# A change to a kernel

A Trainium2 kernel in raw Bass. Each change is traced through the code before it is run; then its result is given, and at the end why.

## The inputs

From the reference program:

~~~python
kernel_name = 'mk_prb_d2_jaxref_r8_3b51f5'
~~~

The reference program's inputs, by name, type and shape:

~~~text
L0_attn_x: float32 [1, 2048, 128]
L0_attn_gamma: float32 [128]
L0_attn_w_q: float32 [128, 1024]
L0_attn_w_kv: float32 [128, 2048]
L0_attn_null_kv: float32 [16, 4, 64]
L0_attn_q_scale: float32 [64]
L0_attn_k_scale: float32 [64]
L0_attn_w_out: float32 [1024, 128]
L0_ffn_ln_g: float32 [128]
L0_ffn_ln_b: float32 [128]
L0_ffn_Wr: float32 [128, 7]
L0_ffn_W1: float32 [7, 128, 512]
L0_ffn_W3: float32 [7, 128, 512]
L0_ffn_W2: float32 [7, 512, 128]
L0_ffn_W1s: float32 [128, 512]
L0_ffn_W3s: float32 [128, 512]
L0_ffn_W2s: float32 [512, 128]
L1_attn_W_q: float32 [128, 128]
L1_attn_b_q: float32 [128]
L1_attn_W_k: float32 [128, 128]
L1_attn_b_k: float32 [128]
L1_attn_W_v: float32 [128, 128]
L1_attn_b_v: float32 [128]
L1_attn_W_o: float32 [128, 128]
L1_attn_b_o: float32 [128]
L1_ffn_Wg: float32 [128, 8]
L1_ffn_W1: float32 [8, 128, 512]
L1_ffn_b1: float32 [8, 512]
L1_ffn_W2: float32 [8, 512, 128]
L1_ffn_b2: float32 [8, 128]
~~~

## The kernel

This version passes the check below. Parts that the changes do not touch are left out, as marked.

~~~python
from contextlib import ExitStack
import numpy as np
import concourse.bass as bass
from concourse import mybir
ALU = mybir.AluOpType
ACT = mybir.ActivationFunctionType
F32 = mybir.dt.float32
F16 = mybir.dt.float16
BF16 = mybir.dt.bfloat16
AX_X = mybir.AxisListType.X
P = 128
D = 128
T = 2048
NT = T // P
QW = 512
NQB = T // QW
TPQ = QW // P
# ... lines 18 to 24 left out
H0 = 16
DH0 = 64
PAIRS = H0 // 2
# ... lines 28 to 38 left out
def flat(ap):
    return ap.rearrange("o a b -> (o a) b")
def chain(eng, sem):
    count = [0]
    def link(ins):
        count[0] += 1
        ins.then_inc(sem, 1)
        eng.wait_ge(sem, count[0])
    return link
BLOCKS0 = [(-1, -1)] + [(qb, kb) for qb in range(NQB) for kb in range(TPQ * qb + TPQ)]
NB0 = len(BLOCKS0)
REAL0 = NB0 - 1
# ... lines 51 to 53 left out
        end, at, n = NULLS + P * (qt + 1), 0, 0
# ... lines 55 to 91 left out
def prepare(nc, mem, layer, dram):
    routed = E - 1 if layer == 0 else E
    capacity = CAP0 if layer == 0 else CAP1
    with ExitStack() as ctx:
        def sb(name, shape, dt=F32):
            return ctx.enter_context(nc.sbuf_tensor(f"{name}_{layer}", shape, dt))
        def sem(name):
            return ctx.enter_context(nc.semaphore(f"{name}_{layer}"))
        xn = sb("xn", [P, NT, D])
        cen = sb("cen", [P, NT, D])
        sq = sb("sq", [P, NT, D])
# ... lines 103 to 115 left out
        before = sb("before", [P, 2 * NT, E])
# ... lines 117 to 119 left out
        turned = [ctx.enter_context(nc.psum_tensor(f"turned{n}_{layer}", [P, QW], F32)) for n in range(NQB)]
        ps_log = ctx.enter_context(nc.psum_tensor(f"ps_log_{layer}", [P, NT, 32], F32))
# ... lines 122 to 125 left out
        step = sem("step")
# ... lines 127 to 174 left out
        def _(dve):
# ... lines 176 to 277 left out
            else:
# ... lines 279 to 283 left out
                for n in range(NQB):
                    dve.wait_ge(bias_ready, n + 1)
                    acc = mem.acc[:, TPQ * n:TPQ * n + TPQ, :].rearrange("p t d -> p (t d)")
# ... lines 287 to 311 left out
        def _(pe):
# ... lines 313 to 315 left out
            for t in range(NT):
                at = P * (t % TPQ)
# ... lines 318 to 321 left out
            for t in range(NT):
                pe.wait_ge(hT_ready, t // TPQ + 1)
                last = pe.matmul(ps_log[:, t, 0:routed], mem.hT[:, P * t:P * t + P], w_router[:, 0:routed],
# ... lines 325 to 337 left out
def experts(nc, mem, layer, dram):
    with ExitStack() as ctx:
        def sb(name, shape, dt=F32):
            return ctx.enter_context(nc.sbuf_tensor(f"f_{name}_{layer}", shape, dt))
        def sem(name):
            return ctx.enter_context(nc.semaphore(f"f_{name}_{layer}"))
        def banks(name, n):
            return [ctx.enter_context(nc.psum_tensor(f"f_{name}{k}_{layer}", [P, QW], F32)) for k in range(n)]
# ... lines 346 to 363 left out
        added = sem("added")
# ... lines 365 to 386 left out
        def _(pe):
            def up(k, q, f, unit):
                if unit is not None:
                    pe.wait_ge(hidden_ready, unit)
                bank = f % 2
                rows = slice(P * f, P * f + P)
                cols = slice(QW * q, QW * q + QW)
                mm = pe.matmul(ps_a[bank][:, :], w1[k][:, rows], mem.hT[:, cols], start=True, stop=True)
                if gated:
                    mm = pe.matmul(ps_b[bank][:, :], w3[k][:, rows], mem.hT[:, cols], start=True, stop=True)
                mm.then_inc(up_done, 1)
            def down(k, q, ready, free):
                pe.wait_ge(hidden_ready, ready)
                pe.wait_ge(added, free)
                for j in range(TPQ):
                    for f in range(FC):
                        mm = pe.matmul(ps_y[q % 2][:, P * j:P * j + P], hidden[:, q % 2, f, P * j:P * j + P],
                                       w2[k][:, f, :], start=(f == 0), stop=(f == FC - 1))
                mm.then_inc(down_done, 1)
# ... lines 406 to 432 left out
        def _(dve):
            def add_up(k, q, done, at):
                dve.wait_ge(down_done, done)
                for j in range(TPQ):
                    t = TPQ * q + j
                    ins = dve.scalar_tensor_tensor(out=mem.acc[:, t, :], in0=ps_y[q % 2][:, P * j:P * j + P],
                                                   scalar=gate[:, k, t:t + 1], in1=mem.acc[:, t, :],
                                                   op0=ALU.mult, op1=ALU.add)
                ins.then_inc(added, 1)
            dve.memset(gate[:, :, :], 0.0).then_inc(added, 1)
            with dve.Fori(0, E // 2) as i:
                for k in range(2):
                    dve.wait_ge(added, i * (2 * NQB) + NQB * k + 1)
                    dve.tensor_copy(gate[:, k, :].unsqueeze(2), mem.gates[:, :, bass.ds(2 * i + k, 1)]).then_inc(gate_ready, 1)
                    dve.wait_ge(gate_ready, i * 2 + k + 1)
                    for q in range(NQB):
                        for f in range(FC):
                            n = UPS * k + FC * q + f
                            if gated:
                                dve.wait_ge(act_done, i * (2 * UPS) + n + 1)
                                dve.tensor_tensor(hidden[:, q % 2, f, :], act_out[:, f % 2, :], ps_b[f % 2][:, :],
                                                  ALU.mult).then_inc(hidden_ready, 1)
                            if f == FC - 1 and q > 0:
                                add_up(k, q - 1, i * (2 * NQB) + NQB * k + q, None)
                    add_up(k, NQB - 1, i * (2 * NQB) + NQB * (k + 1), None)
SLOT_HEAD = 8
MAX_AT = spread(range(NC0), SLOT_HEAD, 33, NB0)
# ... lines 460 to 466 stand in the diff
        if x == 0 and more:
# ... lines 468 to 475 stand in the diff
    for part in range(x + 1):
        for units in misc_units(part, more):
            for kind, _ in units:
# ... lines 479 to 489 stand in the diff
        def sb(name, shape, dt=F32):
            return ctx.enter_context(nc.sbuf_tensor(f"a0_{name}", shape, dt))
        def sem(name):
            return ctx.enter_context(nc.semaphore(f"a0_{name}"))
# ... lines 494 to 500 stand in the diff
        ssm = sb("ssm", [P, NT * 4])
        rnorm = sb("rnorm", [P, NT * 4])
        q_hi = sb("q_hi", [P, T], F16)
        q_lo = sb("q_lo", [P, T], F16)
        k_hi = sb("k_hi", [P, T], F16)
        k_lo = sb("k_lo", [P, T], F16)
        q_both = [sb(f"q_both{x}", [P, T], F16) for x in range(2)]
        k_both = [sb(f"k_both{x}", [P, T], F16) for x in range(2)]
# ... lines 509 to 521 stand in the diff
        neg_max = sb("neg_max", [P, NT], F16)
        max_row = sb("max_row", [NT, P], F16)
        scratch = nc.dram_tensor("max_rows", (2, NT, P), F16).ap()
        ps_st = banks("ps_st", 2)
        ps_ot = banks("ps_ot", 2)
        ps_mx = banks("ps_mx", 2)
        ps_misc = banks("ps_misc", 2)
        w_loaded = sem("w_loaded")
        wo_loaded = sem("wo_loaded")
        zeroed = sem("zeroed")
        rows_loaded = sem("rows_loaded")
        head_loaded = [sem(f"head_loaded{x}") for x in range(2)]
        v_copied = sem("v_copied")
        st_full = sem("st_full")
        exp_done = sem("exp_done")
        pv_done = sem("pv_done")
        ot_read = sem("ot_read")
# ... lines 539 to 542 left out
        misc_full = sem("misc_full")
        misc_done = sem("misc_done")
        row_stored = sem("row_stored")
        row_loaded = sem("row_loaded")
        sq_done = sem("sq_done")
        ss_done = sem("ss_done")
        ssm_ready = sem("ssm_ready")
# ... lines 550 to 556 stand in the diff
                units = misc_units(x, more)
                for b in range(NB0):
                    yield x, b, BLOCKS0[b], (MAX_AT[b] if x == 0 or more else []), units[b]
        @block.sync
        def _(sp):
            def load_head(x, h):
                half = slice(DH0 * x, DH0 * x + DH0)
                low, high = slice(0, DH0), slice(DH0, P)
                done = head_loaded[x]
                sp.dma_start(k_ext[x][low, NULLS:KW], k_hi[half, :]).then_inc(done, 16)
                sp.dma_start(q_max[x][low, :], q_hi[half, :]).then_inc(done, 16)
                sp.dma_start(k_both[x][low, :], k_hi[half, :]).then_inc(done, 16)
                sp.dma_start(k_both[x][high, :], k_lo[half, :]).then_inc(done, 16)
                sp.dma_start(q_both[x][low, :], q_hi[half, :]).then_inc(done, 16)
                sp.dma_start(q_both[x][high, :], q_hi[half, :]).then_inc(done, 16)
                sp.dma_start(q_rest[x][low, :], q_lo[half, :]).then_inc(done, 16)
                sp.dma_start(q_max[x][ROW_POS:ROW_POS + 1, :], dram["slope_rows"][bass.ds(h, 1), :, :]
                             .rearrange("h t o -> h (t o)")).then_inc(done, 16)
# ... lines 575 to 581 stand in the diff
                sp.wait_ge(row_stored, 16 * n + 16)
                sp.dma_start(q_rest[x][ROW_ONE:ROW_ONE + 1, :],
                             scratch[x:x + 1, :, :].rearrange("o t p -> o (t p)")).then_inc(row_loaded, 16)
            def step(i, more):
                if more:
                    sp.wait_ge(misc_full, MISC_FIRST + i * MISC_PER)
# ... lines 588 to 594 stand in the diff
                    load_head(0, 2 * i + 2)
                    turn_row(0, 2 * i + 2, MISC_FIRST + i * MISC_PER + turn_done(1, more))
# ... lines 597 to 609 stand in the diff
            turn_row(0, 0, MISC_FIRST)
            with sp.Fori(0, PAIRS - 1) as i:
                step(i, True)
            step(PAIRS - 1, False)
        @block.tensor
        def _(pe):
            def transpose(c, bank):
                at = P * (c // NQB)
                for j in range(TPQ):
                    mm = pe.transpose(ps_misc[bank][:, P * j:P * j + P], raw[:, TPQ * (c % NQB) + j, at:at + P],
                                      mem.ident[:, :])
                mm.then_inc(misc_full, 1)
            def unit(kind, n, free, bank, turns, pairs):
                if free is not None:
                    pe.wait_ge(misc_done, free)
                if kind == "proj":
                    if n == 0:
                        pe.wait_ge(w_loaded, 16 * pairs + 16)
                    pe.matmul(ps_misc[bank][:, 0:3 * P], mem.yaT[:, P * n:P * n + P], w_qkv[:, :],
                              start=True, stop=True).then_inc(misc_full, 1)
                elif kind == "trans":
                    pe.wait_ge(qn_done, pairs * NQB + n % NQB + 1)
                    transpose(n, bank)
                elif kind == "turn":
# ... lines 634 to 647 stand in the diff
                qt, _, a, z = CHUNKS0[c]
                if free is not None:
                    pe.wait_ge(mx_done, free)
                bank = ps_mx[c % 2]
                diag = z == NULLS + P * (qt + 1)
                mm = pe.matmul(bank[:, 0:z - a], q_max[x][:, P * qt:P * qt + P], k_ext[x][:, a:z],
                               start=True, stop=not diag)
                if diag:
                    mm = pe.matmul(bank[:, z - a - P:z - a], mem.ident_b[:, :], mem.mask_qb[:, :],
                                   start=False, stop=True)
                mm.then_inc(mx_full, 1)
            def scores(x, b):
                qb, kb = BLOCKS0[b]
                bank = ps_st[(NB0 * x + b) % 2]
                if b == 0:
                    for q in range(NQB):
                        cols = slice(QW * q, QW * q + QW)
                        rows = slice(32 * q, 32 * q + 32)
                        pe.matmul(bank[rows, :], null_k[x][:, 0:32], q_both[x][:, cols], start=True, stop=False)
                        mm = pe.matmul(bank[rows, :], null_k[x][:, 32:64], q_rest[x][:, cols], start=False, stop=True)
                else:
                    c0 = max(P * (kb - TPQ * qb), 0)
                    cols = slice(QW * qb + c0, QW * qb + QW)
                    keys = slice(P * kb, P * kb + P)
                    diag = kb >= TPQ * qb
                    pe.matmul(bank[:, c0:QW], k_both[x][:, keys], q_both[x][:, cols], start=True, stop=False)
                    mm = pe.matmul(bank[:, c0:QW], k_ext[x][:, NULLS + P * kb:NULLS + P * kb + P], q_rest[x][:, cols],
                                   start=False, stop=not diag)
                    if diag:
                        mm = pe.matmul(bank[:, c0:c0 + P], mem.ident_b[:, :], mem.mask_kb[:, P:2 * P],
# ... lines 678 to 698 stand in the diff
                before = None
                for x, b, _, maxes, units in steps(more):
                    if b == 0:
                        pe.wait_ge(head_loaded[x], i * (16 * HEAD_LOADS) + 16 * HEAD_LOADS)
                        pe.wait_ge(v_copied, 2 * i + x + 1)
                        pe.wait_ge(row_loaded, i * 32 + 16 * x + 16)
                    if NB0 * x + b >= 2:
                        pe.wait_ge(exp_done, i * (2 * NB0) + NB0 * x + b - 1)
                    scores(x, b)
                    for c in maxes:
                        if c == 0:
                            pe.wait_ge(head_loaded[1 - x], (i + x) * (16 * HEAD_LOADS) + 16 * HEAD_LOADS)
                        chunk(1 - x, c, NC0 + i * (2 * NC0) + chunks - 1)
                        chunks += 1
# ... lines 713 to 728 stand in the diff
            for c in range(NC0):
                chunk(0, c, c - 1 if c >= 2 else None)
            unit("turn", 0, PROJECT - 1, PROJECT % 2, 0, 0)
            with pe.Fori(0, PAIRS - 1) as i:
                step(i, True)
            step(PAIRS - 1, False)
        @block.scalar
        def _(act):
            def high(c, full, bank, pairs):
                cols = slice(QW * (c % NQB), QW * (c % NQB) + QW)
                act.wait_ge(misc_full, full)
                if pairs is not None:
                    act.wait_ge(head_loaded[1], pairs)
                k = c // NQB
                dst = (q_hi, k_hi)[k]
# ... lines 744 to 750 stand in the diff
                    if (x, b) == (0, 3):
                        act.wait_ge(misc_done, MISC_FIRST + i * MISC_PER)
                        copy_values(1)
                    if (x, b) == (1, 6) and more:
                        act.wait_ge(pv_done, i * (2 * REAL0) + REAL0)
                        act.wait_ge(misc_done, MISC_FIRST + i * MISC_PER + PROJECT)
                        copy_values(0)
                    act.wait_ge(st_full, i * (2 * NB0) + NB0 * x + b + 1)
                    bank = ps_st[(NB0 * x + b) % 2]
                    if b == 0:
                        act.activation(null_p[x][:, :], bank[:, :], ACT.Exp, bias=table[x][:, 16:17]).then_inc(exp_done, 1)
                    else:
# ... lines 763 to 811 stand in the diff
                ps = ps_misc[bank]
                dve.wait_ge(misc_full, full)
                if kind == "proj":
                    if n == 0 and pairs is not None:
                        dve.wait_ge(v_copied, 2 * pairs)
                    dve.tensor_copy(raw[:, n, :], ps[:, 0:3 * P]).then_inc(misc_done, 1)
                elif kind == "trans":
                    cols = slice(QW * (n % NQB), QW * (n % NQB) + QW)
                    k = n // NQB
                    hi, lo = ((q_hi, q_lo), (k_hi, k_lo))[k]
                    dve.wait_ge(hi_done, (0 if pairs is None else pairs * (2 * NQB)) + n + 1)
                    dve.scalar_tensor_tensor(out=lo[:, cols], in0=ps[:, :], scalar=mem.scales[:, k:k + 1],
                                             in1=hi[:, cols], op0=ALU.mult, op1=ALU.subtract).then_inc(misc_done, 1)
                elif kind == "turn":
# ... lines 826 to 841 stand in the diff
                dve.reduce_max(maxima[:, qt, n:n + 1], ps_mx[c % 2][:, 0:z - a], AX_X).then_inc(mx_done, 1)
            def finish_max(x, all_done, turns):
                dve.wait_ge(mx_done, all_done)
# ... lines 845 to 863 stand in the diff
                        chunk(c, NC0 + i * (2 * NC0) + chunks)
                        if c == NC0 - 1:
                            finish_max(1 - x, NC0 + i * (2 * NC0) + chunks, 2 * i + 1 + x)
# ... lines 867 to 883 stand in the diff
                unit("proj", t, t + 1, t % 2, None, None)
            for g in range(NQB):
                sums(g, 0)
            for c in range(2 * NQB):
                unit("trans", c, NT + c + 1, (NT + c) % 2, None, None)
# ... lines 889 to 892 left out
            unit("turn", 0, PROJECT + 1, PROJECT % 2, None, None)
            with dve.Fori(0, PAIRS - 1) as i:
                step(i, True)
            step(PAIRS - 1, False)
# ... lines 897 to 906 left out
        for s, (qb, m) in enumerate(SLOTS1):
# ... lines 908 to 913 left out
    for units in units1(more):
# ... lines 915 to 921 left out
def project1(nc, mem, dram, parts, values_all):
    with ExitStack() as ctx:
        def sb(name, shape, dt=F32):
            return ctx.enter_context(nc.sbuf_tensor(f"p1_{name}", shape, dt))
        def sem(name):
            return ctx.enter_context(nc.semaphore(f"p1_{name}"))
# ... lines 928 to 930 left out
        raw = sb("raw", [P, NT, 3 * P])
# ... lines 932 to 936 left out
        part = sb("part", [P, 2, PARTS, NT, P], BF16)
        part_t = sb("part_t", [P, 2, T], BF16)
        ps = [ctx.enter_context(nc.psum_tensor(f"p1_ps{k}", [P, QW], F32)) for k in range(2)]
        ps_t = [ctx.enter_context(nc.psum_tensor(f"p1_pt{k}", [P, 2 * QW], BF16)) for k in range(4)]
        loaded = sem("loaded")
        projected = sem("projected")
        step = sem("step")
# ... lines 944 to 961 left out
        def _(pe):
# ... lines 963 to 968 left out
            for n in range(2 * PARTS):
                pe.wait_ge(parts_ready, n + 1)
                for half in range(2):
# ... lines 972 to 974 left out
                    for j in range(NT // 2):
                        mm = pe.transpose(ps_t[u % 4][:, P * j:P * j + P],
# ... lines 977 to 997 left out
        def _(dve):
# ... lines 999 to 1004 left out
            for k in range(2):
# ... lines 1006 to 1015 left out
                for n in range(PARTS):
                    ins = dve.tensor_copy(part[:, k, n, :, :], turned[:, :, :])
# ... lines 1018 to 1027 left out
def attend1(nc, mem, dram, parts, values_all):
    with ExitStack() as ctx:
        def sb(name, shape, dt=F32):
            return ctx.enter_context(nc.sbuf_tensor(f"a1_{name}", shape, dt))
        def sem(name):
            return ctx.enter_context(nc.semaphore(f"a1_{name}"))
        qs = [[sb(f"qs{x}{a}", [P, T], BF16) for a in range(2)] for x in range(2)]
        ks = [[sb(f"ks{x}{a}", [P, T], BF16) for a in range(2)] for x in range(2)]
        values = [sb(f"values{x}", [P, NT, 2, 32]) for x in range(2)]
        w_out = [sb(f"w_out{x}", [P, D]) for x in range(2)]
        select = sb("select", [P, P])
        prob = sb("prob", [P, 2, 2, 2, QW])
        sums = sb("sums", [P, 2, QW])
        rden = sb("rden", [P, QW])
        out_t = sb("out_t", [P, QW])
# ... lines 1043 to 1048 left out
        ps_ot = ctx.enter_context(nc.psum_tensor("a1_ot", [P, QW], F32))
        ps_mx = [ctx.enter_context(nc.psum_tensor(f"a1_mx{k}", [P, QW], F32)) for k in range(2)]
        ps_misc = ctx.enter_context(nc.psum_tensor("a1_misc", [P, QW], F32))
        zeroed = sem("zeroed")
# ... lines 1053 to 1056 left out
        exp_done = sem("exp_done")
        pv_done = sem("pv_done")
        ot_read = sem("ot_read")
# ... lines 1060 to 1063 left out
        misc_full = sem("misc_full")
        misc_done = sem("misc_done")
        den_step = sem("den_step")
# ... lines 1067 to 1099 left out
            def step(i, more):
                turn_row(1, 2 * i + 1, 1 + i * MISC_PER1 + before1("turn", 1 - 1, 0, more))
                if more:
                    sp.wait_ge(pv_done, i * (2 * NS1) + NS1)
                    load_group(0, 2 * i + 2)
                    sp.wait_ge(misc_done, 1 + i * MISC_PER1 + before1("out", 0, NQB - 1, more))
                    load_out(0, 2 * i + 2)
                    turn_row(0, 2 * i + 2, 1 + i * MISC_PER1 + before1("turn", 1, 0, more))
                    sp.wait_ge(pv_done, i * (2 * NS1) + 2 * NS1)
                    load_group(1, 2 * i + 3)
                    sp.wait_ge(misc_done, 1 + i * MISC_PER1 + MISC_PER1)
                    load_out(1, 2 * i + 3)
# ... lines 1112 to 1161 left out
            def weighted(i, n, x, s):
                qb, m = SLOTS1[s]
                c0 = max(P * (2 * m - TPQ * qb), 0)
                pe.wait_ge(exp_done, i * (4 * NS1) + 2 * n + 2)
                if m == 0 and NQB * x + qb >= 1:
                    pe.wait_ge(ot_read, i * (2 * NQB) + NQB * x + qb)
                for a in range(2):
                    for k in range(2):
                        rows = slice(64 * a + 32 * k, 64 * a + 32 * k + 32)
                        mm = pe.matmul(ps_ot[rows, c0:QW], values[x][:, 2 * m + k, a, :], prob[:, n % 2, a, k, c0:QW],
                                       start=(m == 0), stop=(m == TPQ * (qb + 1) // 2 - 1))
                mm.then_inc(pv_done, 1)
# ... lines 1174 to 1221 left out
        def _(act):
            def step(i):
                for n in range(2 * NS1):
                    s = n % NS1
                    qb, m = SLOTS1[s]
                    c0 = max(P * (2 * m - TPQ * qb), 0)
                    for a in range(2):
                        act.wait_ge(st_full, i * (4 * NS1) + 2 * n + a + 1)
                        if n >= 2:
                            act.wait_ge(pv_done, i * (2 * NS1) + n - 1)
                        act.activation(prob[:, n % 2, a, :, c0:QW], ps_st[a][:, :, c0:QW], ACT.Exp,
                                       scale=SCALE1).then_inc(exp_done, 1)
# ... lines 1234 to 1236 left out
        def _(dve):
# ... lines 1238 to 1251 left out
            def step(i, more):
                done = 0
                chunks = 0
                ends = {upto1(x, qb) - 1: (x, qb) for x in range(2) for qb in range(NQB)}
                for n, x, s, maxes, units in slots(more):
# ... lines 1257 to 1262 left out
                    for kind, gx, qb in units:
                        full = 1 + i * MISC_PER1 + done + 1
# ... lines 1265 to 1272 left out
                        else:
                            dve.wait_ge(misc_full, full)
                            acc = mem.acc[:, TPQ * qb:TPQ * qb + TPQ, :].rearrange("p t d -> p (t d)")
# ... lines 1276 to 1301 left out
def build(nc, dram, out, phases="0af1AFs"):
    mem = Memory()
    with ExitStack() as ctx:
        def sb(name, shape, dt=F32):
            return ctx.enter_context(nc.sbuf_tensor(name, shape, dt))
        mem.acc = sb("acc", [P, NT, D])
        mem.y = sb("y", [P, NT, D])
        mem.hT = sb("hT", [P, T])
        mem.yaT = sb("yaT", [P, T])
        mem.gates = sb("gates", [P, NT, E])
        mem.ident = sb("ident_f", [P, P])
        mem.ident_b = sb("ident_b", [P, P], BF16)
        mem.ident_h = sb("ident_h", [P, P], F16)
        mem.mask_q = sb("mask_qf", [P, P])
        mem.mask_k = sb("mask_kf", [P, 2 * P])
        mem.mask_qb = sb("mask_qb", [P, P], BF16)
        mem.mask_kb = sb("mask_kb", [P, 2 * P], BF16)
        mem.lower = sb("lower_f", [P, P])
        mem.lower_b = sb("lower_b", [P, P], BF16)
        mem.ones_b = sb("ones_b", [P, P], BF16)
        mem.minus_half = sb("minus_half", [P, 4 * NT])
        mem.scales = sb("scales_s", [P, 2])
        mem.null_ops = sb("null_ops", [P, H0, 66], F16)
# ... lines 1325 to 1378 left out
def laid_out(v):
    w = {"x": v["L0_attn_x"].reshape(T, D)}
    w["vecs"] = np.stack([v["L0_attn_gamma"], v["L0_ffn_ln_g"], v["L0_ffn_ln_b"]], 1)
    w["scales"] = np.stack([np.tile(v["L0_attn_q_scale"], 2), np.tile(v["L0_attn_k_scale"], 2)], 1)
    nkv = v["L0_attn_null_kv"].reshape(H0, NULLS, 2, DH0)
    w["null_k"] = nkv[:, :, 0].reshape(H0 * NULLS, DH0)
    nv = np.zeros((H0, P, DH0), np.float32)
    for q in range(NQB):
        nv[:, 32 * q:32 * q + NULLS] = nkv[:, :, 1]
    w["null_v"] = nv
# ... lines 1389 to 1395 stand in the diff
    w["w3_0"] = np.concatenate([v["L0_ffn_W3"], v["L0_ffn_W3s"][None]])
    w2 = np.concatenate([v["L0_ffn_W2"], v["L0_ffn_W2s"][None]])
    w["w2_0"] = w2.reshape(E, FC, P, D).transpose(0, 2, 1, 3).reshape(E, P, FC * D)
    w["w1_1"] = v["L1_ffn_W1"]
    w["w2_1"] = v["L1_ffn_W2"].reshape(E, FC, P, D).transpose(0, 2, 1, 3).reshape(E, P, FC * D)
    w["b1_1"] = v["L1_ffn_b1"].reshape(E, FC, P).transpose(0, 2, 1)
    b2 = np.zeros((NT, E, NT, D), np.float32)
    for t in range(NT):
        b2[t, :, t] = v["L1_ffn_b2"]
    w["b2_1"] = b2.reshape(P, NT * D)
    def turned(m):
        return m.reshape(H1, DH1 // 2, 2, -1).transpose(2, 0, 1, 3).reshape(D, -1)
    w["w_qkv1"] = np.concatenate([turned(v["L1_attn_W_q"]).T, turned(v["L1_attn_W_k"]).T, v["L1_attn_W_v"].T], 1)
    w["b_qkv1"] = np.concatenate([turned(v["L1_attn_b_q"])[:, 0], turned(v["L1_attn_b_k"])[:, 0], v["L1_attn_b_v"]])[None]
# ... lines 1410 to 1418 left out
    arrays, dram = {}, {}
# ... lines 1420 to 1423 left out
        dram[name] = nc.dram_tensor(f"in_{name}", a.shape, mybir.dt.from_np(a.dtype), kind="ExternalInput").ap()
# ... lines 1425 to 1428 left out
~~~

## The check

Each version is built for the chip and then run in the instruction-level simulator with its race detector on. The run must end, and the outputs must be finite and agree with the reference within bounds. A version can fail by a data race, a semaphore race, a deadlock, NaN or inf, wrong values, a read of memory that it has not written, or a refusal by the build. The simulator fills memory that was never written with NaN and refuses most reads of bytes that still belong to an earlier tile. The race detector takes semaphore waits and drains, with what follows from them, as order. Queue order serves between TensorE's matmuls and transposes, except in the row-tile case below; on another engine it does not order a compute instruction's write after an earlier compute instruction's read, whatever the distance. It also counts as data races, when nothing orders them, two engines on one PSUM bank and 32-partition quadrant, reads included; two matmuls from different row tiles of one tiling mode into one bank and quadrant; and two Pool instructions in which different Q7 cores both read or both write the same 16 partitions, the cores being counted from each operand's start partition. A wait on an engine's compute instruction covers its earlier compute instructions. Most reads of SBUF or PSUM bytes last written under another tensor's name are refused, padding included.

## Change 1, to the kernel above

~~~diff
--- before.py
+++ after.py
@@ -460,7 +460,12 @@
 TURN_AT = 35
 PROJ_AT = spread(range(NT), SLOT_HEAD, 23, NB0)
 TRANS_AT = spread(range(2 * NQB), 28, TURN_AT, NB0)
-OUT_AT = {8: 0, 16: 1, 28: 2}
+OUT_AT = {9: 0, 17: 1, 29: 2}
+OUT_LATE = 4
+SQUARE_AT, POWER_AT, NORM_AT = ({first + TPQ * g: g for g in range(NQB)} for first in (12, 15, 17))
+TAKE_AT = {divmod(NB0 * x + sum(TPQ * q + TPQ for q in range(qb + 1)) + 3, NB0): (x, qb)
+           for x in range(2) for qb in range(NQB)}
+NPROB = 8
 def misc_units(x, more):
     out = [[] for _ in range(NB0)]
     for b in range(NB0):
@@ -468,8 +473,10 @@
             out[b] += [("proj", t) for t in PROJ_AT[b]] + [("trans", c) for c in TRANS_AT[b]]
         if b == TURN_AT and (x == 0 or more):
             out[b].append(("turn", 0))
-        if x == 1 and b in OUT_AT:
-            out[b].append(("out", OUT_AT[b]))
+        if b in OUT_AT:
+            out[b] += [("den", (x, OUT_AT[b])), ("out", (x, OUT_AT[b]))]
+        if x == 1 and b == OUT_LATE:
+            out[b] += [("den", (0, NQB - 1)), ("out", (0, NQB - 1))]
     return out
 def turn_done(x, more):
     done = 0
@@ -479,11 +486,26 @@
                 done += 1
                 if part == x and kind == "turn":
                     return done
+def den_done(x, qb, more):
+    done = 0
+    for part in range(2):
+        for units in misc_units(part, more):
+            for kind, n in units:
+                done += 1
+                if (kind, n) == ("den", (x, qb)):
+                    return done
+def proj_done(g):
+    done = 0
+    for units in misc_units(0, True):
+        for kind, n in units:
+            done += 1
+            if (kind, n) == ("proj", TPQ * g + TPQ - 1):
+                return done
 def upto(x, qb):
     return REAL0 * x + sum(TPQ * q + TPQ for q in range(qb + 1))
 PROJECT = NT + 2 * NQB
 MISC_FIRST = PROJECT + 1
-MISC_PER = PROJECT + 2 + NQB
+MISC_PER = PROJECT + 2 + 4 * NQB
 HEAD_LOADS = 12
 def attention0(nc, mem, dram):
     with ExitStack() as ctx:
@@ -494,7 +516,7 @@
         def banks(name, n):
             return [ctx.enter_context(nc.psum_tensor(f"a0_{name}{k}", [P, QW], F32)) for k in range(n)]
         w_qkv = sb("w_qkv", [P, 3 * P])
-        w_out = sb("w_out", [P, D])
+        w_out = sb("w_out", [P, 2, D])
         raw = sb("raw", [P, NT, 3 * P])
         sq = sb("sq", [P, 2, TPQ, 2 * P])
         ssq = sb("ssq", [P, NT * 4])
@@ -509,13 +531,16 @@
         q_rest = [sb(f"q_rest{x}", [P, T], F16) for x in range(2)]
         q_max = [sb(f"q_max{x}", [P, T], F16) for x in range(2)]
         k_ext = [sb(f"k_ext{x}", [P, KW], F16) for x in range(2)]
-        values = [sb(f"values{x}", [P, NT, P]) for x in range(2)]
+        values = [sb(f"values{x}", [P, NT, DH0]) for x in range(2)]
         null_k = [sb(f"null_k{x}", [P, 64], F16) for x in range(2)]
-        null_v = [sb(f"null_v{x}", [P, P]) for x in range(2)]
+        null_v = [sb(f"null_v{x}", [P, DH0]) for x in range(2)]
         table = [sb(f"table{x}", [P, 17 + NT]) for x in range(2)]
-        prob = sb("prob", [P, 4, QW])
+        prob = sb("prob", [P, NPROB, QW])
+        prob_sum = sb("prob_sum", [P, NQB, QW])
+        ones_col = sb("ones_col", [P, 1])
+        null_ones = sb("null_ones", [P, DH0])
         null_p = [sb(f"null_p{x}", [P, QW]) for x in range(2)]
-        rden = sb("rden", [P, QW])
+        rden = sb("rden", [P, NT])
         out_t = sb("out_t", [P, T])
         maxima = sb("maxima", [P, NT, MAXCH])
         max_all = sb("max_all", [P, NT])
@@ -550,7 +575,7 @@
         rn_ready = sem("rn_ready")
         qn_done = sem("qn_done")
         hi_done = sem("hi_done")
-        den_step = sem("den_step")
+        added = sem("added")
         block = ctx.enter_context(nc.Block())
         def steps(more):
             for x in range(2):
@@ -575,7 +600,7 @@
                 sp.dma_start(table[x][:, :], flat(dram["head_table"][bass.ds(h, 1), :, :])).then_inc(done, 16)
                 sp.dma_start(null_k[x][:, :].unsqueeze(1), mem.null_ops[:, bass.ds(h, 1), 0:64]).then_inc(done, 16)
                 sp.dma_start(k_ext[x][:, 0:NULLS].unsqueeze(1), mem.null_ops[:, bass.ds(h, 1), 64:66]).then_inc(done, 16)
-                sp.dma_start(null_v[x][:, DH0 * x:DH0 * x + DH0], flat(dram["null_v"][bass.ds(h, 1), :, :])).then_inc(done, 16)
+                sp.dma_start(null_v[x][:, :], flat(dram["null_v"][bass.ds(h, 1), :, :])).then_inc(done, 16)
             def turn_row(x, n, done):
                 sp.wait_ge(misc_done, done)
                 sp.dma_start(scratch[x, :, :], max_row[:, :]).then_inc(row_stored, 16)
@@ -588,7 +613,7 @@
                     sp.dma_start(w_qkv[:, :], flat(dram["w_qkv"][bass.ds(i + 1, 1), :, :])).then_inc(w_loaded, 16)
                 else:
                     sp.wait_ge(misc_full, MISC_FIRST + i * MISC_PER)
-                sp.dma_start(w_out[:, :], flat(dram["w_out"][bass.ds(i, 1), :, :])).then_inc(wo_loaded, 16)
+                sp.dma_start(w_out[:, :, :], dram["w_out"][bass.ds(2 * i, 2), :, :].rearrange("x p d -> p x d")).then_inc(wo_loaded, 16)
                 turn_row(1, 2 * i + 1, MISC_FIRST + i * MISC_PER + turn_done(0, more))
                 if more:
                     sp.wait_ge(pv_done, i * (2 * REAL0) + REAL0)
@@ -597,13 +622,12 @@
                     sp.wait_ge(pv_done, i * (2 * REAL0) + 2 * REAL0)
                     load_head(1, 2 * i + 3)
             sp.dma_start(w_qkv[:, :], dram["w_qkv"][0]).then_inc(w_loaded, 16)
-            sp.wait_ge(zeroed, 8)
+            sp.dma_start(null_ones[:, :], dram["null_ones"]).then_inc(rows_loaded, 16)
+            sp.wait_ge(zeroed, 7)
             for x in range(2):
                 for n, row in enumerate((ROW_ONE, ROW_POS)):
                     sp.dma_start(k_ext[x][row:row + 1, :], dram["key_rows"][n:n + 1, :]).then_inc(rows_loaded, 16)
-                ones_at = DH0 * (1 - x)
-                sp.dma_start(null_v[x][:, ones_at:ones_at + DH0], dram["null_ones"]).then_inc(rows_loaded, 16)
-            sp.wait_ge(rows_loaded, 16 * 6)
+            sp.wait_ge(rows_loaded, 16 * 5)
             sp.wait_ge(misc_done, PROJECT)
             load_head(0, 0)
             load_head(1, 1)
@@ -634,14 +658,24 @@
                     pe.wait_ge(max_step, 2 * turns + 2)
                     pe.transpose(ps_misc[bank][:, :].bitcast(F16)[0:NT, 0:P], neg_max[:, :],
                                  mem.ident_h[:, :]).then_inc(misc_full, 1)
-            def output(i, qb, bank, free):
+            def sums(i, x, qb, bank, free):
                 pe.wait_ge(misc_done, free)
-                pe.wait_ge(ot_read, i * (2 * NQB) + NQB + qb + 1)
-                if qb == 0:
+                pe.wait_ge(added, i * (2 * REAL0) + upto(x, qb))
+                null = slice(32 * qb, 32 * qb + 32)
+                for j in range(TPQ):
+                    tile = slice(P * j, P * j + P)
+                    pe.matmul(ps_misc[bank][:, j:j + 1], prob_sum[:, qb, tile], ones_col[:, :], start=True, stop=False)
+                    mm = pe.matmul(ps_misc[bank][:, j:j + 1], null_p[x][null, tile], null_ones[null, 0:1],
+                                   start=False, stop=True)
+                mm.then_inc(misc_full, 1)
+            def output(i, x, qb, bank, free):
+                pe.wait_ge(misc_done, free)
+                pe.wait_ge(ot_read, i * (2 * NQB) + NQB * x + qb + 1)
+                if (x, qb) == (0, 0):
                     pe.wait_ge(wo_loaded, 16 * i + 16)
                 for j in range(TPQ):
                     at = QW * qb + P * j
-                    mm = pe.matmul(ps_misc[bank][:, P * j:P * j + P], out_t[:, at:at + P], w_out[:, :],
+                    mm = pe.matmul(ps_misc[bank][:, P * j:P * j + P], out_t[:, at:at + P], w_out[:, x, :],
                                    start=True, stop=True)
                 mm.then_inc(misc_full, 1)
             def chunk(x, c, free):
@@ -678,21 +712,21 @@
                                        start=False, stop=True)
                 mm.then_inc(st_full, 1)
             def weighted(i, x, b):
-                if b == 0:
-                    return
                 qb, kb = BLOCKS0[b]
                 bank = ps_ot[qb % 2]
-                n = REAL0 * x + b - 1
                 pe.wait_ge(exp_done, i * (2 * NB0) + NB0 * x + b + 1)
-                if kb == 0:
+                if kb == 1:
                     if NQB * x + qb >= 2:
                         pe.wait_ge(ot_read, i * (2 * NQB) + NQB * x + qb - 1)
                     rows = slice(32 * qb, 32 * qb + 32)
-                    pe.matmul(bank[:, :], null_v[x][rows, :], null_p[x][rows, :], start=True, stop=False)
-                c0 = max(P * (kb - TPQ * qb), 0)
+                    pe.matmul(bank[0:DH0, :], null_v[x][rows, :], null_p[x][rows, :], start=True, stop=False)
                 last = kb == TPQ * qb + TPQ - 1
-                mm = pe.matmul(bank[:, c0:QW], values[x][:, kb, :], prob[:, n % 4, c0:QW], start=False, stop=last)
-                mm.then_inc(pv_done, 1)
+                for back, half in ((1, slice(DH0, P)), (0, slice(0, DH0))):
+                    c0 = max(P * (kb - back - TPQ * qb), 0)
+                    n = REAL0 * x + b - 1 - back
+                    mm = pe.matmul(bank[half, c0:QW], values[x][:, kb - back, :], prob[:, n % NPROB, c0:QW],
+                                   start=kb - back == 0, stop=last)
+                mm.then_inc(pv_done, 2)
             def step(i, more):
                 done = 0
                 chunks = 0
@@ -713,16 +747,20 @@
                     for kind, n in units:
                         free = MISC_FIRST + i * MISC_PER + done - 1
                         bank = (MISC_FIRST + done) % 2
-                        if kind == "out":
-                            output(i, n, bank, free)
+                        if kind == "den":
+                            sums(i, *n, bank, free)
+                        elif kind == "out":
+                            output(i, *n, bank, free)
                         else:
                             unit(kind, n, free, bank, 2 * i + 1 + x, i + 1)
                         done += 1
-                    if before is not None:
-                        weighted(i, *before)
-                    before = (x, b)
+                    if b % 2 == 0:
+                        if before is not None:
+                            weighted(i, *before)
+                        before = (x, b) if b > 0 else None
                 weighted(i, *before)
-                output(i, NQB - 1, (MISC_FIRST + done) % 2, MISC_FIRST + i * MISC_PER + done - 1)
+                sums(i, 1, NQB - 1, (MISC_FIRST + done) % 2, MISC_FIRST + i * MISC_PER + done - 1)
+                output(i, 1, NQB - 1, (MISC_FIRST + done + 1) % 2, MISC_FIRST + i * MISC_PER + done)
             for u, (kind, n) in enumerate([("proj", t) for t in range(NT)] + [("trans", c) for c in range(2 * NQB)]):
                 unit(kind, n, u - 1 if u >= 2 else None, u % 2, 0, 0)
             pe.wait_ge(head_loaded[0], 16 * HEAD_LOADS)
@@ -744,7 +782,12 @@
                 act.activation(dst[:, cols], ps_misc[bank][:, :], ACT.Copy, scale=mem.scales[:, k:k + 1]).then_inc(hi_done, 1)
             def copy_values(x):
                 at = 2 * P + DH0 * x
-                act.activation(values[x][:, :, DH0 * x:DH0 * x + DH0], raw[:, :, at:at + DH0], ACT.Copy).then_inc(v_copied, 1)
+                act.activation(values[x][:, :, :], raw[:, :, at:at + DH0], ACT.Copy).then_inc(v_copied, 1)
+            def squares(pairs, g, projected):
+                if g >= 2:
+                    act.wait_ge(ss_done, pairs * NQB + g - 1)
+                act.wait_ge(misc_done, projected)
+                act.activation(sq[:, g % 2, :, :], raw[:, TPQ * g:TPQ * g + TPQ, 0:2 * P], ACT.Square).then_inc(sq_done, 1)
             def step(i, more):
                 done = 0
                 for x, b, (qb, kb), _, units in steps(more):
@@ -763,49 +806,79 @@
                         n = REAL0 * x + b - 1
                         c0 = max(P * (kb - TPQ * qb), 0)
                         at = kb - TPQ * qb + TPQ * (NQB - 1)
-                        if n >= 4:
-                            act.wait_ge(pv_done, i * (2 * REAL0) + n - 3)
-                        act.activation(prob[:, n % 4, c0:QW], bank[:, c0:QW], ACT.Exp,
+                        if n >= NPROB:
+                            act.wait_ge(pv_done, i * (2 * REAL0) + (n - NPROB) // 2 * 2 + 2)
+                            act.wait_ge(added, i * (2 * REAL0) + (n - NPROB) // 2 * 2 + 2)
+                        act.activation(prob[:, n % NPROB, c0:QW], bank[:, c0:QW], ACT.Exp,
                                        bias=table[x][:, at:at + 1]).then_inc(exp_done, 1)
                     for kind, n in units:
                         done += 1
                         if kind == "trans":
                             high(n, MISC_FIRST + i * MISC_PER + done, (MISC_FIRST + done - 1) % 2, (i + 1) * (16 * HEAD_LOADS))
+                    if x == 0 and more and b in SQUARE_AT:
+                        g = SQUARE_AT[b]
+                        squares(i + 1, g, MISC_FIRST + i * MISC_PER + proj_done(g))
+            for g in range(NQB):
+                squares(0, g, TPQ * g + TPQ)
             for c in range(2 * NQB):
                 high(c, NT + c + 1, (NT + c) % 2, None)
-            act.wait_ge(misc_done, NT)
-            act.wait_ge(zeroed, 8)
             copy_values(0)
             with act.Fori(0, PAIRS - 1) as i:
                 step(i, True)
             step(PAIRS - 1, False)
         @block.gpsimd
         def _(pool):
-            def norms(pairs, misc):
-                for g in range(NQB):
-                    if g >= 2:
-                        pool.wait_ge(ss_done, pairs * NQB + g - 1)
-                    pool.wait_ge(misc_done, misc + TPQ * g + TPQ)
-                    rows = raw[:, TPQ * g:TPQ * g + TPQ, 0:2 * P]
-                    pool.tensor_tensor(sq[:, g % 2, :, :], rows, rows, ALU.mult).then_inc(sq_done, 1)
-                pool.wait_ge(ssm_ready, pairs + 1)
-                pool.tensor_tensor(rnorm[:, :], ssm[:, :], mem.minus_half[:, :], ALU.pow).then_inc(rn_ready, 1)
-                pool.wait_ge(rn_ready, pairs + 1)
-                for g in range(NQB):
-                    rows = raw[:, TPQ * g:TPQ * g + TPQ, 0:2 * P].rearrange("p t (g d) -> p t g d", d=DH0)
-                    r = rnorm[:, 4 * TPQ * g:4 * TPQ * (g + 1)].rearrange("p (t g) -> p t g", g=4)
-                    pool.tensor_tensor(rows, rows, r.unsqueeze(3).to_broadcast([P, TPQ, 4, DH0]),
-                                       ALU.mult).then_inc(qn_done, 1)
+            def power(pairs, g):
+                at = slice(4 * TPQ * g, 4 * TPQ * (g + 1))
+                pool.wait_ge(ssm_ready, pairs * NQB + g + 1)
+                pool.tensor_tensor(rnorm[:, at], ssm[:, at], mem.minus_half[:, at], ALU.pow).then_inc(rn_ready, 1)
+            def normalise(pairs, g):
+                pool.wait_ge(rn_ready, pairs * NQB + g + 1)
+                rows = raw[:, TPQ * g:TPQ * g + TPQ, 0:2 * P].rearrange("p t (g d) -> p t g d", d=DH0)
+                r = rnorm[:, 4 * TPQ * g:4 * TPQ * (g + 1)].rearrange("p (t g) -> p t g", g=4)
+                pool.tensor_tensor(rows, rows, r.unsqueeze(3).to_broadcast([P, TPQ, 4, DH0]),
+                                   ALU.mult).then_inc(qn_done, 1)
+            def add(i, x, b, more):
+                qb, kb = BLOCKS0[b]
+                n = REAL0 * x + b - 1
+                c0 = max(P * (kb - TPQ * qb), 0)
+                into = prob_sum[:, qb, :]
+                if kb == 0:
+                    return
+                pool.wait_ge(exp_done, i * (2 * NB0) + NB0 * x + b + 1)
+                if kb == 1:
+                    if x == 1:
+                        pool.wait_ge(misc_full, MISC_FIRST + i * MISC_PER + den_done(0, qb, more))
+                    if c0 > 0:
+                        first = prob[:, (n - 1) % NPROB, 0:c0]
+                        pool.tensor_tensor(into[:, 0:c0], first, first, ALU.max).then_inc(added, 1)
+                    pool.tensor_tensor(into[:, c0:QW], prob[:, (n - 1) % NPROB, c0:QW], prob[:, n % NPROB, c0:QW],
+                                       ALU.add).then_inc(added, 1 if c0 > 0 else 2)
+                else:
+                    pool.wait_ge(added, i * (2 * REAL0) + n)
+                    pool.tensor_tensor(into[:, c0:QW], into[:, c0:QW], prob[:, n % NPROB, c0:QW],
+                                       ALU.add).then_inc(added, 1)
+            def step(i, more):
+                for x, b, _, _, _ in steps(more):
+                    if b > 0:
+                        add(i, x, b, more)
+                    if x == 0 and more:
+                        if b in POWER_AT:
+                            power(i + 1, POWER_AT[b])
+                        if b in NORM_AT:
+                            normalise(i + 1, NORM_AT[b])
             link = chain(pool, zeroed)
+            link(pool.memset(ones_col[:, :], 1.0))
             for x in range(2):
-                ones_at = DH0 * (1 - x)
                 link(pool.memset(q_rest[x][DH0:P, :], 0.0))
                 link(pool.memset(q_max[x][DH0:P, :], 0.0))
                 link(pool.memset(k_ext[x][DH0:P, :], 0.0))
-                link(pool.memset(values[x][:, :, ones_at:ones_at + DH0], 1.0))
-            norms(0, 0)
+            for g in range(NQB):
+                power(0, g)
+                normalise(0, g)
             with pool.Fori(0, PAIRS - 1) as i:
-                norms(i + 1, MISC_FIRST + i * MISC_PER)
+                step(i, True)
+            step(PAIRS - 1, False)
         @block.vector
         def _(dve):
             def unit(kind, n, full, bank, pairs, turns):
@@ -826,16 +899,24 @@
                     if turns is not None:
                         dve.wait_ge(row_stored, 16 * turns)
                     dve.tensor_copy(max_row[:, :], ps[:, :].bitcast(F16)[0:NT, 0:P]).then_inc(misc_done, 1)
+                elif kind == "den":
+                    at = TPQ * n[1]
+                    dve.reciprocal(rden[:, at:at + TPQ], ps[:, 0:TPQ]).then_inc(misc_done, 1)
                 elif kind == "out":
-                    acc = mem.acc[:, TPQ * n:TPQ * n + TPQ, :].rearrange("p t d -> p (t d)")
-                    dve.tensor_tensor(acc, ps[:, :], acc, ALU.add).then_inc(misc_done, 1)
+                    dve.wait_ge(misc_done, full - 1)
+                    for j in range(TPQ):
+                        t = TPQ * n[1] + j
+                        ins = dve.scalar_tensor_tensor(out=mem.acc[:, t, :], in0=ps[:, P * j:P * j + P],
+                                                       scalar=rden[:, t:t + 1], in1=mem.acc[:, t, :],
+                                                       op0=ALU.mult, op1=ALU.add)
+                    ins.then_inc(misc_done, 1)
             def sums(g, base):
                 dve.wait_ge(sq_done, base + g + 1)
                 view = sq[:, g % 2, :, :].rearrange("p t (g d) -> p (t g) d", d=DH0)
                 dve.reduce_sum(ssq[:, 4 * TPQ * g:4 * TPQ * (g + 1)], view, AX_X).then_inc(ss_done, 1)
-                if g == NQB - 1:
-                    dve.wait_ge(ss_done, base + NQB)
-                    dve.tensor_scalar(ssm[:, :], ssq[:, :], 1e-24, None, ALU.max).then_inc(ssm_ready, 1)
+                dve.wait_ge(ss_done, base + g + 1)
+                at = slice(4 * TPQ * g, 4 * TPQ * (g + 1))
+                dve.tensor_scalar(ssm[:, at], ssq[:, at], 1e-24, None, ALU.max).then_inc(ssm_ready, 1)
             def chunk(c, full):
                 qt, n, a, z = CHUNKS0[c]
                 dve.wait_ge(mx_full, full)
@@ -845,19 +926,12 @@
                 dve.reduce_max(max_all[:, :], maxima[:, :, :], AX_X).then_inc(max_step, 1)
                 dve.wait_ge(max_step, 2 * turns + 1)
                 dve.tensor_tensor(neg_max[:, :], table[x][:, 17:17 + NT], max_all[:, :], ALU.subtract).then_inc(max_step, 1)
-            def normalise(i, x, qb):
-                n = NQB * x + qb
-                own, other = slice(DH0 * x, DH0 * x + DH0), slice(DH0 * (1 - x), DH0 * (1 - x) + DH0)
-                bank = ps_ot[qb % 2]
+            def take_out(i, x, qb):
                 dve.wait_ge(pv_done, i * (2 * REAL0) + upto(x, qb))
-                dve.reciprocal(rden[own, :], bank[other, :]).then_inc(den_step, 1)
-                dve.wait_ge(den_step, i * (2 * NQB) + n + 1)
-                dve.tensor_tensor(out_t[own, QW * qb:QW * qb + QW], bank[own, :], rden[own, :], ALU.mult).then_inc(ot_read, 1)
+                dve.tensor_copy(out_t[:, QW * qb:QW * qb + QW], ps_ot[qb % 2][:, :]).then_inc(ot_read, 1)
             def step(i, more):
                 done = 0
                 chunks = 0
-                groups = 0
-                before = None
                 for x, b, _, maxes, units in steps(more):
                     for c in maxes:
                         chunks += 1
@@ -867,17 +941,13 @@
                     for kind, n in units:
                         unit(kind, n, MISC_FIRST + i * MISC_PER + done + 1, (MISC_FIRST + done) % 2, i + 1, 2 * i + 1 + x)
                         done += 1
-                        if kind == "proj" and n >= 5 and n % TPQ == 1:
-                            sums(groups, (i + 1) * NQB)
-                            groups += 1
-                    if groups == NQB - 1 and x == 0 and b == 25:
-                        sums(groups, (i + 1) * NQB)
-                        groups += 1
-                    if before is not None and before[1] >= 0 and before[2] == TPQ * before[1] + TPQ - 1:
-                        normalise(i, before[0], before[1])
-                    before = (x, *BLOCKS0[b])
-                normalise(i, before[0], before[1])
-                unit("out", NQB - 1, MISC_FIRST + i * MISC_PER + done + 1, (MISC_FIRST + done) % 2, None, None)
+                    if x == 0 and more and b - 1 in SQUARE_AT:
+                        sums(SQUARE_AT[b - 1], (i + 1) * NQB)
+                    if (x, b) in TAKE_AT:
+                        take_out(i, *TAKE_AT[x, b])
+                take_out(i, 1, NQB - 1)
+                unit("den", (1, NQB - 1), MISC_FIRST + i * MISC_PER + done + 1, (MISC_FIRST + done) % 2, None, None)
+                unit("out", (1, NQB - 1), MISC_FIRST + i * MISC_PER + done + 2, (MISC_FIRST + done + 1) % 2, None, None)
             dve.memset(maxima[:, :, :], -BIG).then_inc(cleared, 1)
             dve.wait_ge(cleared, 1)
             for t in range(NT):
@@ -1389,7 +1459,7 @@
     wq = v["L0_attn_w_q"].reshape(D, PAIRS, P)
     wk, wv = v["L0_attn_w_kv"].reshape(D, 2, PAIRS, P).transpose(1, 0, 2, 3)
     w["w_qkv"] = np.concatenate([wq, wk, wv], 2).transpose(1, 0, 2)
-    w["w_out"] = v["L0_attn_w_out"].reshape(PAIRS, P, D)
+    w["w_out"] = np.tile(v["L0_attn_w_out"].reshape(H0, DH0, D), (1, 2, 1))
     w["router0"] = v["L0_ffn_Wr"]
     w["router1"] = v["L1_ffn_Wg"]
     w["w1_0"] = np.concatenate([v["L0_ffn_W1"], v["L0_ffn_W1s"][None]])
~~~

### Trace

**Step 1, the diff in order.**
- Schedule: `OUT_AT` {9,17,29}, `OUT_LATE` 4, `SQUARE_AT` 12,16,20,24, `POWER_AT` 15,19,23,27, `NORM_AT` 17,21,25,29, `TAKE_AT`, `NPROB` 8; new `den`/`out` units.
- `den_done`, `proj_done` added; `MISC_PER` = 24+2+16 = 42.
- Buffers: `w_out` [P,2,D], `values` and `null_v` 64 wide, `prob` 8 slots, new `prob_sum`, `ones_col`, `null_ones`, `rden` [P,NT]. Semaphore `added` replaces `den_step`.
- sync: new loads, `zeroed` 7, `rows_loaded` 80.
- tensor: new `sums`, `output` per head, `weighted` per pair of blocks in two column halves, `pv_done` by 2.
- scalar: `squares`, new waits before `prob` is rewritten.
- gpsimd: `power`, `normalise`, `add`.
- vector: `den`, `out` with `rden`, per-group `sums`, `take_out`.
- host: `w_out` tiled to (16,128,128).

**Step 2, arithmetic.** Blocks: b=0 null, qb0 1..4, qb1 5..12, qb2 13..24, qb3 25..40; NB0=41, REAL0=40. Every odd kb falls on an even b. For kb=1, the null matmul starts partitions 0:64 over all columns. `start=kb - back == 0` is true for back=1, which writes 64:128 from c0=0, and false for back=0, which adds onto the null part. For qb0, kb=1 has c0=128 and adds to columns 128.. only. The `first_mm` region is bank × written quadrants by the Trainium skill's PSUM page, so the upper start does not touch quadrants 0 and 1. `out_t` holds even kb above and odd kb plus null below; the tiled `w_out` rows sum the two. Division per token afterwards is equivalent.

**Step 3, denominators.** `sums` puts `prob_sum` × ones into column j with start, then adds `null_p` rows 32qb..+32 against `null_ones`. Does the start for j+1 spoil column j? It clears bits, not data, and group j is already closed. Do different row tiles of one mode meet in a bank? Within one call every null matmul uses row 32qb; the next qb's call is separated by `misc_done`, and in `ps_ot` by `ot_read`. The K=128 matmul is a different mode. The pair null then full was already in `weighted`; full then null is new here, so it remains a small risk concerning how order across modes is modelled.

**Step 4, counts of `added`.** kb=0 adds nothing. kb=1, qb0: 1+1; other qb: 2; kb≥2: 1. After block n with kb≥1 the count is n+1. Examples: b=2 gives 2, b=4 gives 4 = `upto(0,0)`, b=6 gives 6, x=1 b=40 gives 80. `pool.wait_ge(added, i*80+n)` for b=3 is 2, the earlier result. Columns 0:128 of qb0 are copied by max of `first` with itself; 128.. are the sum. Each read of a `prob` slot starts at a column its exp wrote.

**Step 5, is `prob` reused early?** At n=8, scalar waits for both counts at 2, the pair (0,1). At n=40: 34, covering slot n=32. At n=79: 72, covering n=71. For n<8 of the next iteration there is no explicit wait. Tensor has run the last `weighted` and `sums(i,1,3)`, which waited for `added` = 80(i+1), before the next `scores`; scalar waits for their `st_full`. Closed.

**Step 6, is `prob_sum` rewritten early?** For x=1 gpsimd waits for `misc_full` at `den_done(0,qb)`. For x=0 of the next pair, `exp_done` follows a `st_full` that follows all earlier `sums` on tensor. Its in-place adds wait for `added`. All operands start at partition 0, so each Q7 core keeps its 16 partitions. `null_p` is rewritten behind the same later `st_full`.

**Step 7, `ps_ot` and `out_t`.** `TAKE_AT` gives (0,7),(0,15),(0,27),(1,2),(1,7),(1,15),(1,27), and the last follows the loop. Tensor runs the pair ending at b when it reaches b+2: pair 4 at 6, before vector's 7; pair 40 at (1,0), before (1,2). Reuse: qb2 at b=16 waits for `ot_read` 1, qb3 at 28 for 2, head 1 qb0 at (1,4) for 3, qb1 at (1,8) for 4. The next iteration's two banks are covered by `output(i,1,3)`, which waits for 8(i+1). `take_out(1,0)` rewrites `out_t` after vector's `out` (0,0) waited on that matmul's `misc_full`; `take_out(0,3)` likewise follows the previous `out`.

**Step 8, misc counts and banks.** With `more`: 24 proj/trans + 2 turns + 6 + 8 in loops + 2 at the end = 42, even, so banks keep parity. First unit waits `MISC_FIRST-1` = 24; the final den and out use done and done+1, with free one less each. `dve.wait_ge(misc_done, full - 1)` is exactly the den's count, so `rden` is complete. Is `rden` overwritten while read? The next den for the same qb follows a `misc_full` whose tensor wait covers the older `out`. The same route orders `mem.acc`. `w_out` is reloaded after `misc_full` reaches 25+42i, past all previous outputs.

**Step 9, removed waits.** Scalar no longer waits for `misc_done` NT, yet `squares(0,3)` waits for 16 = NT before `copy_values(0)`. It no longer needs `zeroed`, as the ones in `values` are gone. `zeroed` is 1+3·2=7. `rows_loaded` is 1+4=5 loads. The sync engine waits for both before `load_head`, and tensor waits for `head_loaded`, so `ones_col` and `null_ones` are ready. In (1,6), `misc_done` +24 still covers all proj: at most 4 den/out units precede the last proj at b≤23, giving 20.

**Step 10, norms.** `sq` slot g%2: g=2 waits for `ss_done` pairs·4+1. For g=0,1 of a new pair, `misc_done` from later vector work covers the old reads. `ssm_ready` and `rn_ready` count four per pair, and `power` waits for g+1. Writing `rnorm[at]` after gpsimd's old read: new raw passes through the transposes, which waited for `qn_done`. Squares read raw before `normalise` changes it, through `sq_done`, `ss_done`, `ssm_ready`.

**Step 11, deadlock.** Square at 12 feeds vector 13, power 15, normalise 17; last 24, 25, 27, 29. The body of `spread` is left out; with eight units from 28 to 35, c=3, needing the fourth `qn_done`, falls around 31, when scores 29 is already issued. Tensor den at 29 needs `added` 24, behind gpsimd's power at 23, fed by vector 21. Scalar at b=24 (n=23) needs `added` 16. (1,4) needs pair 40 and `take_out` at (1,2). The last `step(…, False)` has no norms, and `den_done` takes `more`. No cycle appears.

**Step 12, legality and space.** Column start 64 with M=64 and row start 32qb with K=32 sit on the array's 32-strips. gpsimd touches SBUF only. Each `out` has one PSUM input. Net growth is about +8+8−8−2+0.5 KiB, near 6 KiB; the visible attention buffers and `mem` sum to about 180 KiB against about 208.

**Step 13, weighing.** No fault follows from the printed lines. The riskiest new access is scalar's rewrite of `prob` slots that gpsimd reads at the iteration edge, closed by `pe.wait_ge(added, ...)` in the final `sums` ahead of the next `st_full`. What remains is `spread` and the full-then-K=32 accumulation in one column. The forecast is a pass.

Verdict before the run: it passes the check (chance of passing: 82 in 100).

### Result

The version was refused by the build.

~~~text
AssertionError: tensor_tensor on nc.gpsimd: max with in0 dt.float32, in1 dt.float32 and out dt.float32 has no Pool-engine datapath: with a floating-point out the Pool engine runs only pow, or add, subtract and mult on floating-point inputs (neuron-cc: NCC_IBIR766 "the Pool engine only supports pow/add/subtract/mult for float TensorTensor", or NCC_IXCG966 / NCC_IXCG083 when in0 is a 32- or 64-bit integer); use nc.vector.tensor_tensor
  line 829, in attention0: @block.gpsimd
  line 880, in _: step(i, True)
  line 864, in step: add(i, x, b, more)
  line 854, in add: pool.tensor_tensor(into[:, 0:c0], first, first, ALU.max).then_inc(added, 1)
~~~

## Trying a fix

The build refuses the Pool instruction `pool.tensor_tensor(into[:, 0:c0], first, first, ALU.max)` in `add`: with float32 output a `tensor_tensor` on the Pool engine runs only pow, add, subtract and mult, and this asks for max. The change introduced the line to start a denominator. For query block 0 at `kb == 1`, `c0` is 128, so key block 1 has no probabilities in columns 0 to 127. Those columns must take key block 0 alone, and the maximum of `first` with itself served as a copy. Columns 128 to 511 are added normally. A repair must supply a legal move of the same values, keeping one increment of `added`, because the following `ALU.add` gives one when `c0 > 0`. A Pool `tensor_copy` does this. Moving it to vector would split the increments over two engines and need further waits. The other printed Pool `tensor_tensor` calls use add, mult or pow.

~~~diff
--- before.py
+++ after.py
@@ -852,5 +852,5 @@
                     if c0 > 0:
                         first = prob[:, (n - 1) % NPROB, 0:c0]
-                        pool.tensor_tensor(into[:, 0:c0], first, first, ALU.max).then_inc(added, 1)
+                        pool.tensor_copy(into[:, 0:c0], first).then_inc(added, 1)
                     pool.tensor_tensor(into[:, c0:QW], prob[:, (n - 1) % NPROB, c0:QW], prob[:, n % NPROB, c0:QW],
                                        ALU.add).then_inc(added, 1 if c0 > 0 else 2)
~~~

The copy writes the same columns from the same probability slot, behind the same `exp_done` wait, and still raises `added` once, so later counts and slot reuse stay as they were. Both operands start at partition 0, so no new meeting of Q7 cores arises. The refusal may have hidden a fault in the vector block or at run time. The full matmul followed by a K=32 matmul in `sums` is the main remaining doubt, but a pass is likely. Chance of passing: 84 in 100.

The patched version passed the check.

The run confirms that `pool.tensor_copy` builds there and that the refusal hid no second fault that this check finds, the K=32 accumulation in `sums` included; the patched version was not run on a chip. The patch cures the fault for the check. It gives up no part of the change, and it keeps the waits and the single increment of `added`. The printed lines show no other place to mend.

## Why change 1 failed

The rule that decides the case comes from the build's message: an operation must be one that its engine has for the given dtypes, and correct values and reachable memory do not supply it. Before the change, the Pool code had no such copy to make. The probabilities went straight to the weighted matmul, where the ones held in `values` and `null_v` gave the denominators, so no running sum had to be started.

On a chip. The build refuses this version, so no program exists and nothing reaches a chip.

The trace in hindsight. Step 12 went wrong. It closed legality with "gpsimd touches SBUF only", which checks the memory but not the operation for that engine and dtype. Step 4 had met the very instruction, "columns 0:128 of qb0 are copied by max of `first` with itself", and judged only its value. The removed Pool code used only `ALU.mult` and `ALU.pow`, and the other printed `ALU.max`, on `ssm`, is issued by vector. That contrast raises the question but does not prove the rule, which the message supplies.

Step 13 forecast a pass with the operation still unchecked, and that forecast was wrong. It named `spread` and the full-then-K=32 accumulation as what remained; the patched version passed with both as they were. Step 12's total of about 180 KiB was stated without its terms, so a reader cannot check it from the trace.

To carry over. When a change gives gpsimd a new floating-point `tensor_tensor`, check the ALU operation itself against what the Pool engine allows (pow, add, subtract, mult), besides its memory and its values; a copy written as `max` of a tensor with itself fails there.
